# A change to a kernel

A Trainium2 kernel in raw Bass. Each change is traced through the code before it is run; then its result is given, and at the end why.

## The inputs

From the reference program:

~~~python
kernel_name = 'mk_flamingo_gated_d1_seqx_r4_9c292c'
~~~

The reference program's inputs, by name, type and shape:

~~~text
x: float32 [16, 128, 256]
ctx_1024: float32 [16, 128, 256]
mask_BxS2_bk0: bool [16, 128]
g_xattn: float32 [1]
g_ffn: float32 [1]
L0_xattn_Wq: float32 [256, 256]
L0_xattn_bq: float32 [256]
L0_xattn_Wk: float32 [256, 256]
L0_xattn_bk: float32 [256]
L0_xattn_Wo: float32 [256, 256]
L0_xattn_bo: float32 [256]
L0_ffn_weights: float32 [256, 256]
L0_ffn_scale: float32 [256]
L0_ffn_bias: float32 [256]
~~~

## The kernel

This version passes the check below.

~~~python
from contextlib import ExitStack
import concourse.bass as bass
from concourse import mybir
ALU = mybir.AluOpType
ACT = mybir.ActivationFunctionType
AX = mybir.AxisListType
F32 = mybir.dt.float32
F32R = mybir.dt.float32r
U8 = mybir.dt.uint8
P = 128
WARM_UP = 18
EPS = 1e-5
CLIP = 100.0
MASKED = 3.0e38
CEILING = 1.5e38
def gated_xattn_ffn(nc, x, ctx, mask, g_xattn, g_ffn, wq, bq, wk, bk, wo, bo, w_ffn, scale_ffn, bias_ffn, out):
    B, S, D = x.shape
    assert S == P and ctx.shape[1] == P
    DC = D // P
    GB = 2
    G = B // GB
    T = GB * P
    x_rows = x.rearrange("b s d -> s b d")
    ctx_rows = ctx.rearrange("b s d -> s b d")
    out_rows = out.rearrange("b s d -> s b d")
    with ExitStack() as stack:
        def sb(name, shape, dt=F32):
            return stack.enter_context(nc.sbuf_tensor(name, shape, dt))
        def sem(name):
            return stack.enter_context(nc.semaphore(name))
        def bank(name):
            return stack.enter_context(nc.psum_tensor(name, [P, 512], F32))
        xT_bank, cT_bank, k_bank, z_bank = bank("ps_xT"), bank("ps_cT"), bank("ps_K"), bank("ps_Z")
        s_banks, o_bank, f_bank = [bank("ps_S0"), bank("ps_S1")], bank("ps_O"), bank("ps_F")
        by_chunk = lambda b: b[:, :].rearrange("p (c t) -> p c t", c=DC)
        by_row = lambda b: b[:, :].rearrange("p (b d) -> p b d", b=GB)
        ps_xT, ps_cT, ps_K = by_chunk(xT_bank), by_chunk(cT_bank), by_chunk(k_bank)
        ps_Z, ps_O, ps_F = by_row(z_bank), by_row(o_bank), by_row(f_bank)
        ps_wT = by_chunk(f_bank)
        ps_S = [s[:, 0:P] for s in s_banks]
        ps_PT = [s[:, P:2 * P] for s in s_banks]
        x_sb, ctx_sb = sb("x_sb", [P, B, D]), sb("ctx_sb", [P, B, D])
        xb_sb, x1_sb, out_sb = sb("xb_sb", [P, B, D]), sb("x1_sb", [P, B, D]), sb("out_sb", [P, B, D])
        xn = sb("xn", [P, B, D])
        mask_u8, mask_add = sb("mask_u8", [P, B, P], U8), sb("mask_add", [P, B, P])
        bn_x, bn_1 = sb("bn_x", [P, B, 6]), sb("bn_1", [P, B, 6])
        mv_x, mv_1 = sb("mv_x", [P, B, 2]), sb("mv_1", [P, B, 2])
        ve_x, ve_1 = sb("ve_x", [P, B]), sb("ve_1", [P, B])
        mr_x, nmr_x = sb("mr_x", [P, B]), sb("nmr_x", [P, B])
        rstd_x, rstd_1 = sb("rstd_x", [P, B]), sb("rstd_1", [P, B])
        smin, psum_p, recip_p = sb("smin", [P, B]), sb("psum_p", [P, B]), sb("recip_p", [P, B])
        xT = sb("xT", [P, 2, DC, T])
        cT_hi, cT_lo = sb("cT_hi", [P, 2, DC, T], F32R), sb("cT_lo", [P, 2, DC, T], F32R)
        K_sb = sb("K_sb", [P, 2, DC, T])
        Z_sb = sb("Z_sb", [P, 2, GB, D])
        t_sb, p_sb, PT_sb = sb("t_sb", [P, 2, GB, P]), sb("p_sb", [P, 2, GB, P]), sb("PT_sb", [P, 2, GB, P])
        x1T_hi, x1T_lo = sb("x1T_hi", [P, 2, DC, T], F32R), sb("x1T_lo", [P, 2, DC, T], F32R)
        y_scaled, y_biased, y_clip = (sb(n, [P, 2, GB, D]) for n in ("y_scaled", "y_biased", "y_clip"))
        wq_sb, wk_sb, wo_sb = sb("wq_sb", [P, DC, D]), sb("wk_sb", [P, DC, D]), sb("wo_sb", [P, DC, D])
        wq_neg = sb("wq_neg", [P, DC, D])
        w_sb, w_sign2, w_mid = sb("w_sb", [P, DC, D]), sb("w_sign2", [P, DC, D]), sb("w_mid", [P, DC, D])
        wqk_hi, wqk_lo = sb("wqk_hi", [P, DC, D], F32R), sb("wqk_lo", [P, DC, D], F32R)
        woT_hi, woT_lo = sb("woT_hi", [P, DC, D], F32R), sb("woT_lo", [P, DC, D], F32R)
        wT = sb("wT", [P, DC, D], F32R)
        wq_sum, wq_off, w_sum, w_mean = (sb(n, [P, DC]) for n in ("wq_sum", "wq_off", "w_sum", "w_mean"))
        vec_rows = sb("vec_rows", [2 * DC, P])
        bq_mean, bk_col, u_col = sb("bq_mean", [P, DC]), sb("bk_col", [P, DC]), sb("u_col", [P, DC])
        bo_sb, bo_g = sb("bo_sb", [P, D]), sb("bo_g", [P, D])
        scale_sb, scale_g = sb("scale_sb", [P, D]), sb("scale_g", [P, D])
        bias_sb, bias_g = sb("bias_sb", [P, 1, D]), sb("bias_g", [P, 1, D])
        gates, tanh_g = sb("gates", [P, 2]), sb("tanh_g", [P, 2])
        lim_pos, lim = sb("lim_pos", [P, 1]), sb("lim", [P, 2])
        ident, minus_half = sb("ident", [P, P]), sb("minus_half", [P, GB])
        ps_vec, ps_u = o_bank[:, 0:2 * DC], o_bank[:, 16:16 + DC]
        x_loaded, ctx_loaded = [sem(f"x_loaded{g}") for g in range(G)], [sem(f"ctx_loaded{g}") for g in range(G)]
        wq_loaded, wk_loaded, vecs_loaded, wo_loaded, w_loaded = (
            sem(n) for n in ("wq_loaded", "wk_loaded", "vecs_loaded", "wo_loaded", "w_loaded"))
        gates_loaded, bo_loaded, scale_loaded, bias_loaded, mask_loaded, stored = (
            sem(n) for n in ("gates_loaded", "bo_loaded", "scale_loaded", "bias_loaded", "mask_loaded", "stored"))
        zeroed, ident_ready, half_ready, mask_ready, tanh_ready = (
            sem(n) for n in ("zeroed", "ident_ready", "half_ready", "mask_ready", "tanh_ready"))
        bo_g_ready, affine_ready, lim_pos_ready, lim_ready = (
            sem(n) for n in ("bo_g_ready", "affine_ready", "lim_pos_ready", "lim_ready"))
        wq_sum_ready, ps_vec_ready, bq_ready, bk_ready, wq_off_ready, wq_neg_ready = (
            sem(n) for n in ("wq_sum_ready", "ps_vec_ready", "bq_ready", "bk_ready", "wq_off_ready", "wq_neg_ready"))
        ps_wqk_ready, wqk_hi_ready, wqk_lo_ready, ps_u_ready, u_ready = (
            sem(n) for n in ("ps_wqk_ready", "wqk_hi_ready", "wqk_lo_ready", "ps_u_ready", "u_ready"))
        ps_woT_ready, woT_hi_ready, woT_lo_ready = (sem(n) for n in ("ps_woT_ready", "woT_hi_ready", "woT_lo_ready"))
        sign2_ready, w_sum_ready, w_mean_ready, w_mid_ready, ps_wT_ready, wT_ready = (
            sem(n) for n in ("sign2_ready", "w_sum_ready", "w_mean_ready", "w_mid_ready", "ps_wT_ready", "wT_ready"))
        xT_prod, cT_prod, K_prod, Z_prod, S_prod, PT_prod, O_prod, x1T_prod, F_prod = (
            sem(n) for n in ("xT_prod", "cT_prod", "K_prod", "Z_prod", "S_prod", "PT_prod", "O_prod", "x1T_prod", "F_prod"))
        bn_x_done, mv_x_done, ve_x_done, rstd_x_done, mr_x_done, nmr_x_done, xn_done, xb_done = (
            sem(n) for n in ("bn_x_done", "mv_x_done", "ve_x_done", "rstd_x_done", "mr_x_done", "nmr_x_done", "xn_done",
                             "xb_done"))
        bn_1_done, mv_1_done, ve_1_done, rstd_1_done = (
            sem(n) for n in ("bn_1_done", "mv_1_done", "ve_1_done", "rstd_1_done"))
        xT_done, cT_hi_done, cT_lo_done, K_done, Z_done = (
            sem(n) for n in ("xT_done", "cT_hi_done", "cT_lo_done", "K_done", "Z_done"))
        t_done, p_done, PT_done, recip_done, x1_done = (
            sem(n) for n in ("t_done", "p_done", "PT_done", "recip_done", "x1_done"))
        x1T_hi_done, x1T_lo_done, scaled_done, biased_done, clip_done, out_done = (
            sem(n) for n in ("x1T_hi_done", "x1T_lo_done", "scaled_done", "biased_done", "clip_done", "out_done"))
        rows = lambda g: slice(g * GB, (g + 1) * GB)
        block = stack.enter_context(nc.Block())
        @block.sync
        def _(sp):
            def load_x(g):
                sp.dma_start(x_sb[:, rows(g), :], x_rows[:, rows(g), :]).then_inc(x_loaded[g], 16)
            def load_ctx(g):
                sp.dma_start(ctx_sb[:, rows(g), :], ctx_rows[:, rows(g), :]).then_inc(ctx_loaded[g], 16)
            sp.dma_start(wq_sb[:], wq.rearrange("(c p) d -> p c d", p=P)).then_inc(wq_loaded, 16)
            load_ctx(0)
            load_x(0)
            load_x(1)
            load_ctx(1)
            sp.dma_start(mask_u8[:], mask.rearrange("(o b) k -> o b k", o=1).to_broadcast([P, B, P])
                         ).then_inc(mask_loaded, 16)
            sp.dma_start(w_sb[:], w_ffn.rearrange("(c p) d -> p c d", p=P)).then_inc(w_loaded, 16)
            sp.dma_start(bo_sb[:], bo.rearrange("(o d) -> o d", o=1).to_broadcast([P, D])).then_inc(bo_loaded, 16)
            sp.dma_start(scale_sb[:], scale_ffn.rearrange("(o d) -> o d", o=1).to_broadcast([P, D])
                         ).then_inc(scale_loaded, 16)
            sp.dma_start(bias_sb[:, 0, :], bias_ffn.rearrange("(o d) -> o d", o=1).to_broadcast([P, D])
                         ).then_inc(bias_loaded, 16)
            for g in range(2, G):
                load_x(g)
                load_ctx(g)
            for g in range(G):
                sp.wait_ge(out_done, g + 1)
                sp.dma_start(out_rows[:, rows(g), :], out_sb[:, rows(g), :]).then_inc(stored, 16)
            sp.wait_ge(stored, 16 * G)
        @block.scalar
        def _(act):
            act.dma_start(wk_sb[:], wk.rearrange("(c p) d -> p c d", p=P)).then_inc(wk_loaded, 16)
            for k, v in enumerate((bq, bk)):
                act.dma_start(vec_rows[k * DC:(k + 1) * DC, :], v.rearrange("(c p) -> c p", p=P)).then_inc(vecs_loaded, 16)
            act.dma_start(wo_sb[:], wo.rearrange("(c p) d -> p c d", p=P)).then_inc(wo_loaded, 16)
            def evict_cT_hi(g):
                act.wait_ge(cT_prod, g + 1)
                nc.scalar.copy(cT_hi[:, g % 2], ps_cT).then_inc(cT_hi_done, 1)
            def normalise_x(g):
                act.wait_ge(nmr_x_done, g + 1)
                for b in range(GB):
                    r = g * GB + b
                    nc.scalar.activation(xn[:, r], x_sb[:, r], ACT.Identity, scale=rstd_x[:, r:r + 1],
                                         bias=nmr_x[:, r:r + 1]).then_inc(xn_done, 1)
            def evict_xT(g):
                act.wait_ge(xT_prod, g + 1)
                nc.scalar.copy(xT[:, g % 2], ps_xT).then_inc(xT_done, 1)
            def evict_K(g):
                act.wait_ge(K_prod, g + 1)
                for m in range(DC):
                    nc.scalar.activation(K_sb[:, g % 2, m], ps_K[:, m], ACT.Identity, bias=u_col[:, m:m + 1]
                                         ).then_inc(K_done, 1)
            def evict_Z(g):
                act.wait_ge(Z_prod, g + 1)
                nc.scalar.copy(Z_sb[:, g % 2], ps_Z).then_inc(Z_done, 1)
            def exp(g):
                for b in range(GB):
                    r = g * GB + b
                    act.wait_ge(t_done, r + 1)
                    nc.scalar.activation(p_sb[:, g % 2, b], t_sb[:, g % 2, b], ACT.Exp, scale=-1.0,
                                         bias=smin[:, r:r + 1], accum_out=psum_p[:, r:r + 1]).then_inc(p_done, 1)
            def evict_PT(g):
                for b in range(GB):
                    act.wait_ge(PT_prod, GB * g + b + 1)
                    nc.scalar.copy(PT_sb[:, g % 2, b], ps_PT[b]).then_inc(PT_done, 1)
            def evict_x1T_hi(g):
                act.wait_ge(x1T_prod, g + 1)
                nc.scalar.copy(x1T_hi[:, g % 2], ps_xT).then_inc(x1T_hi_done, 1)
            evict_cT_hi(0)
            act.wait_ge(gates_loaded, 32)
            nc.scalar.activation(tanh_g[:], gates[:], ACT.Tanh).then_inc(tanh_ready, 1)
            act.wait_ge(ps_wqk_ready, 1)
            nc.scalar.copy(wqk_hi[:], ps_K).then_inc(wqk_hi_ready, 1)
            act.wait_ge(ps_woT_ready, 1)
            act.wait_ge(tanh_ready, 1)
            nc.scalar.activation(woT_hi[:], by_chunk(z_bank), ACT.Identity, scale=tanh_g[:, 0:1]).then_inc(woT_hi_ready, 1)
            normalise_x(0)
            act.wait_ge(u_ready, 1)
            evict_K(0)
            evict_xT(0)
            evict_Z(0)
            for i in range(G + 1):
                if 1 <= i < G:
                    evict_K(i)
                if i >= 1:
                    evict_x1T_hi(i - 1)
                if i + 1 < G:
                    normalise_x(i + 1)
                if 1 <= i < G:
                    evict_Z(i)
                if i < G:
                    exp(i)
                if i + 1 < G:
                    evict_cT_hi(i + 1)
                if i == 0:
                    act.wait_ge(ps_wT_ready, 1)
                    nc.scalar.copy(wT[:], ps_wT).then_inc(wT_ready, 1)
                if i < G:
                    evict_PT(i)
                if i + 1 < G:
                    evict_xT(i + 1)
        @block.gpsimd
        def _(pool):
            nc.gpsimd.memset(ident[:], 0.0).then_inc(zeroed, 1)
            nc.gpsimd.memset(minus_half[:], -0.5).then_inc(half_ready, 1)
            pool.wait_ge(zeroed, 1)
            nc.gpsimd.affine_select(out=ident[:], in_=ident[:], compare_op=ALU.not_equal, fill=1.0, base=0,
                                    pattern=[[-1, P]], channel_multiplier=1).then_inc(ident_ready, 1)
            for k, v in enumerate((g_xattn, g_ffn)):
                pool.dma_start(gates[:, k:k + 1], v.rearrange("(o d) -> o d", o=1).to_broadcast([P, 1])
                               ).then_inc(gates_loaded, 16)
            def norm_of_x(g):
                pool.wait_ge(mv_x_done, GB * (g + 1))
                nc.gpsimd.tensor_scalar(ve_x[:, rows(g)], mv_x[:, rows(g), 1], EPS, None, ALU.add).then_inc(ve_x_done, 1)
                pool.wait_ge(ve_x_done, g + 1)
                nc.gpsimd.tensor_tensor(rstd_x[:, rows(g)], ve_x[:, rows(g)], minus_half[:], ALU.pow).then_inc(rstd_x_done, 1)
                pool.wait_ge(rstd_x_done, g + 1)
                nc.gpsimd.tensor_tensor(mr_x[:, rows(g)], mv_x[:, rows(g), 0], rstd_x[:, rows(g)], ALU.mult).then_inc(mr_x_done, 1)
                pool.wait_ge(mr_x_done, g + 1)
                nc.gpsimd.tensor_scalar(nmr_x[:, rows(g)], mr_x[:, rows(g)], -1.0, 1.0, ALU.mult, ALU.add
                                        ).then_inc(nmr_x_done, 1)
            def rstd_of_x1(g):
                pool.wait_ge(mv_1_done, GB * (g + 1))
                nc.gpsimd.tensor_scalar(ve_1[:, rows(g)], mv_1[:, rows(g), 1], EPS, None, ALU.add).then_inc(ve_1_done, 1)
                pool.wait_ge(ve_1_done, g + 1)
                nc.gpsimd.tensor_tensor(rstd_1[:, rows(g)], ve_1[:, rows(g)], minus_half[:], ALU.pow).then_inc(rstd_1_done, 1)
            def mask_terms(g):
                nc.gpsimd.tensor_scalar(mask_add[:, rows(g)], mask_u8[:, rows(g)], MASKED, 1.0, ALU.mult, ALU.mult
                                        ).then_inc(mask_ready, 1)
            def add_bo(g):
                for b in range(GB):
                    r = g * GB + b
                    nc.gpsimd.tensor_tensor(xb_sb[:, r], x_sb[:, r], bo_g[:], ALU.add).then_inc(xb_done, 1)
            def add_bias(g):
                for b in range(GB):
                    pool.wait_ge(scaled_done, GB * g + b + 1)
                    nc.gpsimd.tensor_tensor(y_biased[:, g % 2, b], y_scaled[:, g % 2, b], bias_g[:, 0], ALU.add
                                            ).then_inc(biased_done, 1)
            pool.wait_ge(half_ready, 1)
            norm_of_x(0)
            pool.wait_ge(mask_loaded, 16)
            mask_terms(0)
            norm_of_x(1)
            pool.wait_ge(tanh_ready, 1)
            pool.wait_ge(bo_loaded, 16)
            nc.gpsimd.tensor_scalar(bo_g[:], bo_sb[:], tanh_g[:, 0:1], 1.0, ALU.mult, ALU.mult).then_inc(bo_g_ready, 1)
            pool.wait_ge(bo_g_ready, 1)
            add_bo(0)
            pool.wait_ge(scale_loaded, 16)
            nc.gpsimd.tensor_scalar(scale_g[:], scale_sb[:], tanh_g[:, 1:2], 1.0, ALU.mult, ALU.mult
                                    ).then_inc(affine_ready, 1)
            pool.wait_ge(bias_loaded, 16)
            nc.gpsimd.tensor_scalar(bias_g[:, 0], bias_sb[:, 0], tanh_g[:, 1:2], 1.0, ALU.mult, ALU.mult
                                    ).then_inc(affine_ready, 1)
            nc.gpsimd.tensor_scalar(lim_pos[:], tanh_g[:, 1:2], CLIP, 1.0, ALU.mult, ALU.mult).then_inc(lim_pos_ready, 1)
            pool.wait_ge(lim_pos_ready, 1)
            nc.gpsimd.tensor_scalar(lim[:, 0:1], tanh_g[:, 1:2], -CLIP, lim_pos[:], ALU.mult, ALU.max).then_inc(lim_ready, 1)
            nc.gpsimd.tensor_scalar(lim[:, 1:2], tanh_g[:, 1:2], -CLIP, lim_pos[:], ALU.mult, ALU.min).then_inc(lim_ready, 1)
            pool.wait_ge(affine_ready, 2)
            for i in range(G + 1):
                if i >= 2:
                    add_bias(i - 2)
                if i >= 1:
                    rstd_of_x1(i - 1)
                if i + 1 < G:
                    mask_terms(i + 1)
                    add_bo(i + 1)
                if i + 2 < G:
                    norm_of_x(i + 2)
        @block.vector
        def _(dve):
            def stats_x(g):
                dve.wait_ge(x_loaded[g], 16)
                for b in range(GB):
                    nc.vector.bn_stats(bn_x[:, g * GB + b], x_sb[:, g * GB + b]).then_inc(bn_x_done, 1)
                for b in range(GB):
                    dve.wait_ge(bn_x_done, GB * g + b + 1)
                    nc.vector.bn_aggr(mv_x[:, g * GB + b], bn_x[:, g * GB + b]).then_inc(mv_x_done, 1)
            def stats_x1(g):
                for b in range(GB):
                    dve.wait_ge(x1_done, GB * g + b + 1)
                    nc.vector.bn_stats(bn_1[:, g * GB + b], x1_sb[:, g * GB + b]).then_inc(bn_1_done, 1)
                for b in range(GB):
                    dve.wait_ge(bn_1_done, GB * g + b + 1)
                    nc.vector.bn_aggr(mv_1[:, g * GB + b], bn_1[:, g * GB + b]).then_inc(mv_1_done, 1)
            def split_cT(g):
                dve.wait_ge(cT_hi_done, g + 1)
                nc.vector.tensor_tensor(cT_lo[:, g % 2], ps_cT, cT_hi[:, g % 2].bitcast(F32), ALU.subtract
                                        ).then_inc(cT_lo_done, 1)
            def split_x1T(g):
                dve.wait_ge(x1T_hi_done, g + 1)
                nc.vector.tensor_tensor(x1T_lo[:, g % 2], ps_xT, x1T_hi[:, g % 2].bitcast(F32), ALU.subtract
                                        ).then_inc(x1T_lo_done, 1)
            def mask_and_min(g):
                dve.wait_ge(mask_ready, g + 1)
                for b in range(GB):
                    r = g * GB + b
                    dve.wait_ge(S_prod, r + 1)
                    nc.vector.tensor_tensor_reduce(t_sb[:, g % 2, b], ps_S[b], mask_add[:, r], 1.0, CEILING,
                                                   ALU.add, ALU.min, smin[:, r:r + 1]).then_inc(t_done, 1)
            def residual(g):
                dve.wait_ge(p_done, GB * (g + 1))
                nc.vector.reciprocal(recip_p[:, rows(g)], psum_p[:, rows(g)]).then_inc(recip_done, 1)
                dve.wait_ge(recip_done, g + 1)
                dve.wait_ge(xb_done, GB * (g + 1))
                dve.wait_ge(O_prod, g + 1)
                for b in range(GB):
                    r = g * GB + b
                    nc.vector.scalar_tensor_tensor(out=x1_sb[:, r], in0=ps_O[:, b], scalar=recip_p[:, r:r + 1],
                                                   in1=xb_sb[:, r], op0=ALU.mult, op1=ALU.add).then_inc(x1_done, 1)
            def scale_y(g):
                if g == 0:
                    dve.wait_ge(affine_ready, 1)
                dve.wait_ge(rstd_1_done, g + 1)
                dve.wait_ge(F_prod, g + 1)
                for b in range(GB):
                    r = g * GB + b
                    nc.vector.scalar_tensor_tensor(out=y_scaled[:, g % 2, b], in0=ps_F[:, b], scalar=rstd_1[:, r:r + 1],
                                                   in1=scale_g[:], op0=ALU.mult, op1=ALU.mult).then_inc(scaled_done, 1)
            def clip_and_add(g):
                if g == 0:
                    dve.wait_ge(lim_ready, 2)
                dve.wait_ge(biased_done, GB * (g + 1))
                nc.vector.tensor_scalar(y_clip[:, g % 2], y_biased[:, g % 2], lim[:, 0:1], lim[:, 1:2], ALU.min, ALU.max
                                        ).then_inc(clip_done, 1)
                dve.wait_ge(clip_done, g + 1)
                nc.vector.tensor_tensor(out_sb[:, rows(g)], y_clip[:, g % 2], x1_sb[:, rows(g)], ALU.add
                                        ).then_inc(out_done, 1)
            dve.wait_ge(wq_loaded, 16)
            nc.vector.tensor_reduce(wq_sum[:], wq_sb[:], AX.X, ALU.add).then_inc(wq_sum_ready, 1)
            dve.wait_ge(ps_vec_ready, 1)
            nc.vector.tensor_scalar(bq_mean[:], ps_vec[:, 0:DC], 1.0 / D, None, ALU.mult).then_inc(bq_ready, 1)
            nc.vector.tensor_copy(bk_col[:], ps_vec[:, DC:2 * DC]).then_inc(bk_ready, 1)
            dve.wait_ge(bq_ready, 1)
            dve.wait_ge(wq_sum_ready, 1)
            nc.vector.scalar_tensor_tensor(out=wq_off[:], in0=wq_sum[:], scalar=1.0 / D, in1=bq_mean[:],
                                           op0=ALU.mult, op1=ALU.subtract).then_inc(wq_off_ready, 1)
            dve.wait_ge(wq_off_ready, 1)
            for c in range(DC):
                nc.vector.tensor_scalar(wq_neg[:, c], wq_sb[:, c], -1.0, wq_off[:, c:c + 1], ALU.mult, ALU.add
                                        ).then_inc(wq_neg_ready, 1)
            split_cT(0)
            stats_x(0)
            dve.wait_ge(wqk_hi_ready, 1)
            nc.vector.tensor_tensor(wqk_lo[:], ps_K, wqk_hi[:].bitcast(F32), ALU.subtract).then_inc(wqk_lo_ready, 1)
            dve.wait_ge(woT_hi_ready, 1)
            nc.vector.scalar_tensor_tensor(out=woT_lo[:], in0=by_chunk(z_bank), scalar=tanh_g[:, 0:1],
                                           in1=woT_hi[:].bitcast(F32), op0=ALU.mult, op1=ALU.subtract
                                           ).then_inc(woT_lo_ready, 1)
            dve.wait_ge(ps_u_ready, 1)
            nc.vector.tensor_copy(u_col[:], ps_u).then_inc(u_ready, 1)
            stats_x(1)
            dve.wait_ge(w_loaded, 16)
            nc.vector.tensor_scalar(w_sign2[:], w_sb[:], 0.0, 2.0, ALU.is_ge, ALU.mult).then_inc(sign2_ready, 1)
            dve.wait_ge(sign2_ready, 1)
            nc.vector.tensor_reduce(w_sum[:], w_sign2[:], AX.X, ALU.add).then_inc(w_sum_ready, 1)
            dve.wait_ge(w_sum_ready, 1)
            nc.vector.tensor_scalar(w_mean[:], w_sum[:], 1.0 / D, None, ALU.mult).then_inc(w_mean_ready, 1)
            dve.wait_ge(w_mean_ready, 1)
            for c in range(DC):
                nc.vector.tensor_scalar(w_mid[:, c], w_sign2[:, c], w_mean[:, c:c + 1], None, ALU.subtract
                                        ).then_inc(w_mid_ready, 1)
            for i in range(G + 1):
                if i >= 1:
                    residual(i - 1)
                    stats_x1(i - 1)
                if i + 2 < G:
                    stats_x(i + 2)
                if i >= 1:
                    split_x1T(i - 1)
                if i < G:
                    mask_and_min(i)
                if i >= 2:
                    clip_and_add(i - 2)
                if i + 1 < G:
                    split_cT(i + 1)
                if i >= 1:
                    scale_y(i - 1)
            for b in range(GB):
                dve.wait_ge(scaled_done, GB * (G - 1) + b + 1)
                nc.vector.tensor_tensor(y_biased[:, (G - 1) % 2, b], y_scaled[:, (G - 1) % 2, b], bias_g[:, 0], ALU.add
                                        ).then_inc(biased_done, 1)
            clip_and_add(G - 1)
        @block.tensor
        def _(pe):
            def transposes(dst, src):
                for b in range(GB):
                    for c in range(DC):
                        last = nc.tensor.transpose(dst[:, c, b * P:(b + 1) * P], src[:, b, c * P:(c + 1) * P], ident[:])
                return last
            def accumulate(dst, pairs):
                for n, (lhsT, rhs) in enumerate(pairs):
                    last = nc.tensor.matmul(dst, lhsT, rhs, start=(n == 0), stop=(n == len(pairs) - 1))
                return last
            def transpose_x(g):
                pe.wait_ge(xn_done, GB * (g + 1))
                if g >= 2:
                    pe.wait_ge(x1T_lo_done, g - 1)
                elif g == 1:
                    pe.wait_ge(xT_done, 1)
                transposes(ps_xT, xn[:, rows(g)]).then_inc(xT_prod, 1)
            def transpose_ctx(g):
                pe.wait_ge(ctx_loaded[g], 16)
                if g >= 1:
                    pe.wait_ge(cT_lo_done, g)
                transposes(ps_cT, ctx_sb[:, rows(g)]).then_inc(cT_prod, 1)
            def transpose_x1(g):
                pe.wait_ge(x1_done, GB * (g + 1))
                pe.wait_ge(xT_done, min(g + 2, G))
                transposes(ps_xT, x1_sb[:, rows(g)]).then_inc(x1T_prod, 1)
            def project_K(g):
                pe.wait_ge(cT_lo_done, g + 1)
                if g >= 1:
                    pe.wait_ge(K_done, DC * g)
                else:
                    pe.wait_ge(wqk_lo_ready, 1)
                for m in range(DC):
                    pairs = []
                    for c in range(DC):
                        w_hi, w_lo = (w[:, c, m * P:(m + 1) * P] for w in (wqk_hi, wqk_lo))
                        pairs += [(w_hi, cT_hi[:, g % 2, c]), (w_hi, cT_lo[:, g % 2, c]), (w_lo, cT_hi[:, g % 2, c])]
                    last = accumulate(ps_K[:, m], pairs)
                last.then_inc(K_prod, 1)
            def project_Z(g):
                pe.wait_ge(cT_lo_done, g + 1)
                if g >= 1:
                    pe.wait_ge(Z_done, g)
                else:
                    pe.wait_ge(woT_lo_ready, 1)
                for b in range(GB):
                    pairs = []
                    for c in range(DC):
                        c_hi, c_lo = (t[:, g % 2, c, b * P:(b + 1) * P] for t in (cT_hi, cT_lo))
                        pairs += [(c_hi, woT_hi[:, c]), (c_hi, woT_lo[:, c]), (c_lo, woT_hi[:, c])]
                    last = accumulate(ps_Z[:, b], pairs)
                last.then_inc(Z_prod, 1)
            def scores(g):
                pe.wait_ge(xT_done, g + 1)
                pe.wait_ge(K_done, DC * (g + 1))
                for b in range(GB):
                    if g >= 1:
                        pe.wait_ge(PT_done, GB * (g - 1) + b + 1)
                    accumulate(ps_S[b], [(xT[:, g % 2, c, b * P:(b + 1) * P], K_sb[:, g % 2, c, b * P:(b + 1) * P])
                                         for c in range(DC)]).then_inc(S_prod, 1)
            def transpose_p(g):
                for b in range(GB):
                    pe.wait_ge(p_done, GB * g + b + 1)
                    nc.tensor.transpose(ps_PT[b], p_sb[:, g % 2, b], ident[:]).then_inc(PT_prod, 1)
            def attend(g):
                pe.wait_ge(Z_done, g + 1)
                if g >= 1:
                    pe.wait_ge(x1_done, GB * g)
                for b in range(GB):
                    pe.wait_ge(PT_done, GB * g + b + 1)
                    last = nc.tensor.matmul(ps_O[:, b], PT_sb[:, g % 2, b], Z_sb[:, g % 2, b], start=True, stop=True)
                last.then_inc(O_prod, 1)
            def ffn(g):
                pe.wait_ge(x1T_lo_done, g + 1)
                if g >= 1:
                    pe.wait_ge(scaled_done, GB * g)
                else:
                    pe.wait_ge(wT_ready, 1)
                for b in range(GB):
                    pairs = []
                    for c in range(DC):
                        pairs += [(t[:, g % 2, c, b * P:(b + 1) * P], wT[:, c]) for t in (x1T_hi, x1T_lo)]
                    last = accumulate(ps_F[:, b], pairs)
                last.then_inc(F_prod, 1)
            pe.wait_ge(ident_ready, 1)
            for _ in range(WARM_UP):
                nc.tensor.transpose(f_bank[:, 0:P], ident[:], ident[:])
            pe.wait_ge(vecs_loaded, 32)
            nc.tensor.transpose(ps_vec, vec_rows[:], ident[0:2 * DC, 0:2 * DC]).then_inc(ps_vec_ready, 1)
            transpose_ctx(0)
            pe.wait_ge(wk_loaded, 16)
            pe.wait_ge(wq_neg_ready, DC)
            for m in range(DC):
                last = accumulate(ps_K[:, m], [(wk_sb[:, e, m * P:(m + 1) * P], wq_neg[:, e]) for e in range(DC)])
            last.then_inc(ps_wqk_ready, 1)
            pe.wait_ge(wo_loaded, 16)
            transposes(by_chunk(z_bank), wo_sb).then_inc(ps_woT_ready, 1)
            pe.wait_ge(bk_ready, 1)
            for m in range(DC):
                last = accumulate(ps_u[:, m:m + 1], [(wq_neg[:, e, m * P:(m + 1) * P], bk_col[:, e:e + 1])
                                                     for e in range(DC)])
            last.then_inc(ps_u_ready, 1)
            project_K(0)
            transpose_x(0)
            project_Z(0)
            for i in range(G + 1):
                if 1 <= i < G:
                    project_K(i)
                if i >= 1:
                    transpose_x1(i - 1)
                if 1 <= i < G:
                    project_Z(i)
                if i < G:
                    scores(i)
                if i + 1 < G:
                    transpose_ctx(i + 1)
                if i >= 1:
                    ffn(i - 1)
                else:
                    pe.wait_ge(w_mid_ready, DC)
                    transposes(ps_wT, w_mid).then_inc(ps_wT_ready, 1)
                if i < G:
                    transpose_p(i)
                if i + 1 < G:
                    transpose_x(i + 1)
                if i < G:
                    attend(i)
_INS = ['x', 'ctx_1024', 'mask_BxS2_bk0', 'g_xattn', 'g_ffn', 'L0_xattn_Wq', 'L0_xattn_bq', 'L0_xattn_Wk', 'L0_xattn_bk',
        'L0_xattn_Wo', 'L0_xattn_bo', 'L0_ffn_weights', 'L0_ffn_scale', 'L0_ffn_bias']
_OUTS = [((16, 128, 256), 'float32')]
def kernel(**inputs):
    import numpy as _np
    import concourse.bacc as _bacc
    from concourse import mybir as _mybir
    from concourse.bass_utils import run_bass_kernel_spmd as _run
    nc = _bacc.Bacc("TRN2", target_bir_lowering=False, num_devices=1)
    arrays, args = {}, []
    for name in _INS:
        a = _np.ascontiguousarray(inputs[name])
        arrays[f"in_{name}_dram"] = a
        args.append(nc.dram_tensor(f"in_{name}_dram", a.shape, _mybir.dt.from_np(a.dtype), kind="ExternalInput").ap())
    for i, (shape, dtype) in enumerate(_OUTS):
        dt = _mybir.dt.from_np(_np.dtype(dtype))
        args.append(nc.dram_tensor(f"out_{i}_dram", shape, dt, kind="ExternalOutput").ap())
    gated_xattn_ffn(nc, *args)
    r = _run(nc, [arrays], core_ids=[0])
    got = tuple(r.results[0][f"out_{i}_dram"] for i in range(len(_OUTS)))
    return got[0]
~~~

## The check

Each version is built for the chip and then run in the instruction-level simulator with its race detector on. The run must end, and the outputs must be finite and agree with the reference within bounds. A version can fail by a data race, a semaphore race, a deadlock, NaN or inf, wrong values, a read of memory that it has not written, or a refusal by the build. The simulator fills memory that was never written with NaN and refuses most reads of bytes that still belong to an earlier tile.

## Change 1, to the kernel above

~~~diff
--- before.py
+++ after.py
@@ -8,7 +8,7 @@
 F32R = mybir.dt.float32r
 U8 = mybir.dt.uint8
 P = 128
-WARM_UP = 18
+WARM_UP = 11
 EPS = 1e-5
 CLIP = 100.0
 MASKED = 3.0e38
@@ -37,6 +37,7 @@
         ps_xT, ps_cT, ps_K = by_chunk(xT_bank), by_chunk(cT_bank), by_chunk(k_bank)
         ps_Z, ps_O, ps_F = by_row(z_bank), by_row(o_bank), by_row(f_bank)
         ps_wT = by_chunk(f_bank)
+        ps_wqk = [s[:, 0:D] for s in s_banks]
         ps_S = [s[:, 0:P] for s in s_banks]
         ps_PT = [s[:, P:2 * P] for s in s_banks]
         x_sb, ctx_sb = sb("x_sb", [P, B, D]), sb("ctx_sb", [P, B, D])
@@ -112,17 +113,22 @@
             sp.dma_start(wq_sb[:], wq.rearrange("(c p) d -> p c d", p=P)).then_inc(wq_loaded, 16)
             load_ctx(0)
             load_x(0)
+            for k, v in enumerate((g_xattn, g_ffn)):
+                sp.dma_start(gates[:, k:k + 1], v.rearrange("(o d) -> o d", o=1).to_broadcast([P, 1])
+                             ).then_inc(gates_loaded, 16)
+            load_ctx(1)
             load_x(1)
-            load_ctx(1)
             sp.dma_start(mask_u8[:], mask.rearrange("(o b) k -> o b k", o=1).to_broadcast([P, B, P])
                          ).then_inc(mask_loaded, 16)
             sp.dma_start(w_sb[:], w_ffn.rearrange("(c p) d -> p c d", p=P)).then_inc(w_loaded, 16)
             sp.dma_start(bo_sb[:], bo.rearrange("(o d) -> o d", o=1).to_broadcast([P, D])).then_inc(bo_loaded, 16)
+            load_x(2)
+            load_ctx(2)
             sp.dma_start(scale_sb[:], scale_ffn.rearrange("(o d) -> o d", o=1).to_broadcast([P, D])
                          ).then_inc(scale_loaded, 16)
             sp.dma_start(bias_sb[:, 0, :], bias_ffn.rearrange("(o d) -> o d", o=1).to_broadcast([P, D])
                          ).then_inc(bias_loaded, 16)
-            for g in range(2, G):
+            for g in range(3, G):
                 load_x(g)
                 load_ctx(g)
             for g in range(G):
@@ -131,9 +137,9 @@
             sp.wait_ge(stored, 16 * G)
         @block.scalar
         def _(act):
-            act.dma_start(wk_sb[:], wk.rearrange("(c p) d -> p c d", p=P)).then_inc(wk_loaded, 16)
             for k, v in enumerate((bq, bk)):
                 act.dma_start(vec_rows[k * DC:(k + 1) * DC, :], v.rearrange("(c p) -> c p", p=P)).then_inc(vecs_loaded, 16)
+            act.dma_start(wk_sb[:], wk.rearrange("(c p) d -> p c d", p=P)).then_inc(wk_loaded, 16)
             act.dma_start(wo_sb[:], wo.rearrange("(c p) d -> p c d", p=P)).then_inc(wo_loaded, 16)
             def evict_cT_hi(g):
                 act.wait_ge(cT_prod, g + 1)
@@ -169,34 +175,36 @@
                 act.wait_ge(x1T_prod, g + 1)
                 nc.scalar.copy(x1T_hi[:, g % 2], ps_xT).then_inc(x1T_hi_done, 1)
             evict_cT_hi(0)
+            for m in range(DC):
+                act.wait_ge(ps_wqk_ready, m + 1)
+                nc.scalar.copy(wqk_hi[:, m], ps_wqk[m]).then_inc(wqk_hi_ready, 1)
             act.wait_ge(gates_loaded, 32)
             nc.scalar.activation(tanh_g[:], gates[:], ACT.Tanh).then_inc(tanh_ready, 1)
-            act.wait_ge(ps_wqk_ready, 1)
-            nc.scalar.copy(wqk_hi[:], ps_K).then_inc(wqk_hi_ready, 1)
             act.wait_ge(ps_woT_ready, 1)
             act.wait_ge(tanh_ready, 1)
             nc.scalar.activation(woT_hi[:], by_chunk(z_bank), ACT.Identity, scale=tanh_g[:, 0:1]).then_inc(woT_hi_ready, 1)
-            normalise_x(0)
             act.wait_ge(u_ready, 1)
             evict_K(0)
             evict_xT(0)
+            evict_cT_hi(1)
+            normalise_x(1)
+            exp(0)
             evict_Z(0)
-            for i in range(G + 1):
-                if 1 <= i < G:
+            act.wait_ge(ps_wT_ready, 1)
+            nc.scalar.copy(wT[:], ps_wT).then_inc(wT_ready, 1)
+            evict_PT(0)
+            evict_xT(1)
+            for i in range(1, G + 1):
+                if i < G:
                     evict_K(i)
-                if i >= 1:
-                    evict_x1T_hi(i - 1)
+                evict_x1T_hi(i - 1)
                 if i + 1 < G:
                     normalise_x(i + 1)
-                if 1 <= i < G:
+                if i < G:
                     evict_Z(i)
-                if i < G:
                     exp(i)
                 if i + 1 < G:
                     evict_cT_hi(i + 1)
-                if i == 0:
-                    act.wait_ge(ps_wT_ready, 1)
-                    nc.scalar.copy(wT[:], ps_wT).then_inc(wT_ready, 1)
                 if i < G:
                     evict_PT(i)
                 if i + 1 < G:
@@ -208,9 +216,6 @@
             pool.wait_ge(zeroed, 1)
             nc.gpsimd.affine_select(out=ident[:], in_=ident[:], compare_op=ALU.not_equal, fill=1.0, base=0,
                                     pattern=[[-1, P]], channel_multiplier=1).then_inc(ident_ready, 1)
-            for k, v in enumerate((g_xattn, g_ffn)):
-                pool.dma_start(gates[:, k:k + 1], v.rearrange("(o d) -> o d", o=1).to_broadcast([P, 1])
-                               ).then_inc(gates_loaded, 16)
             def norm_of_x(g):
                 pool.wait_ge(mv_x_done, GB * (g + 1))
                 nc.gpsimd.tensor_scalar(ve_x[:, rows(g)], mv_x[:, rows(g), 1], EPS, None, ALU.add).then_inc(ve_x_done, 1)
@@ -240,6 +245,10 @@
                                             ).then_inc(biased_done, 1)
             pool.wait_ge(half_ready, 1)
             norm_of_x(0)
+            pool.wait_ge(nmr_x_done, 1)
+            for b in range(GB):
+                nc.gpsimd.tensor_scalar(xn[:, b], x_sb[:, b], rstd_x[:, b:b + 1], nmr_x[:, b:b + 1],
+                                        ALU.mult, ALU.add).then_inc(xn_done, 1)
             pool.wait_ge(mask_loaded, 16)
             mask_terms(0)
             norm_of_x(1)
@@ -341,43 +350,45 @@
             for c in range(DC):
                 nc.vector.tensor_scalar(wq_neg[:, c], wq_sb[:, c], -1.0, wq_off[:, c:c + 1], ALU.mult, ALU.add
                                         ).then_inc(wq_neg_ready, 1)
+            stats_x(0)
             split_cT(0)
-            stats_x(0)
-            dve.wait_ge(wqk_hi_ready, 1)
-            nc.vector.tensor_tensor(wqk_lo[:], ps_K, wqk_hi[:].bitcast(F32), ALU.subtract).then_inc(wqk_lo_ready, 1)
+            for m in range(DC):
+                dve.wait_ge(wqk_hi_ready, m + 1)
+                nc.vector.tensor_tensor(wqk_lo[:, m], ps_wqk[m], wqk_hi[:, m].bitcast(F32), ALU.subtract
+                                        ).then_inc(wqk_lo_ready, 1)
+            dve.wait_ge(ps_u_ready, 1)
+            nc.vector.tensor_copy(u_col[:], ps_u).then_inc(u_ready, 1)
             dve.wait_ge(woT_hi_ready, 1)
             nc.vector.scalar_tensor_tensor(out=woT_lo[:], in0=by_chunk(z_bank), scalar=tanh_g[:, 0:1],
                                            in1=woT_hi[:].bitcast(F32), op0=ALU.mult, op1=ALU.subtract
                                            ).then_inc(woT_lo_ready, 1)
-            dve.wait_ge(ps_u_ready, 1)
-            nc.vector.tensor_copy(u_col[:], ps_u).then_inc(u_ready, 1)
             stats_x(1)
             dve.wait_ge(w_loaded, 16)
             nc.vector.tensor_scalar(w_sign2[:], w_sb[:], 0.0, 2.0, ALU.is_ge, ALU.mult).then_inc(sign2_ready, 1)
             dve.wait_ge(sign2_ready, 1)
             nc.vector.tensor_reduce(w_sum[:], w_sign2[:], AX.X, ALU.add).then_inc(w_sum_ready, 1)
+            mask_and_min(0)
             dve.wait_ge(w_sum_ready, 1)
             nc.vector.tensor_scalar(w_mean[:], w_sum[:], 1.0 / D, None, ALU.mult).then_inc(w_mean_ready, 1)
             dve.wait_ge(w_mean_ready, 1)
             for c in range(DC):
                 nc.vector.tensor_scalar(w_mid[:, c], w_sign2[:, c], w_mean[:, c:c + 1], None, ALU.subtract
                                         ).then_inc(w_mid_ready, 1)
-            for i in range(G + 1):
-                if i >= 1:
-                    residual(i - 1)
-                    stats_x1(i - 1)
+            split_cT(1)
+            stats_x(2)
+            for i in range(1, G + 1):
+                residual(i - 1)
+                stats_x1(i - 1)
                 if i + 2 < G:
                     stats_x(i + 2)
-                if i >= 1:
-                    split_x1T(i - 1)
+                split_x1T(i - 1)
                 if i < G:
                     mask_and_min(i)
                 if i >= 2:
                     clip_and_add(i - 2)
                 if i + 1 < G:
                     split_cT(i + 1)
-                if i >= 1:
-                    scale_y(i - 1)
+                scale_y(i - 1)
             for b in range(GB):
                 dve.wait_ge(scaled_done, GB * (G - 1) + b + 1)
                 nc.vector.tensor_tensor(y_biased[:, (G - 1) % 2, b], y_scaled[:, (G - 1) % 2, b], bias_g[:, 0], ALU.add
@@ -415,7 +426,7 @@
                 if g >= 1:
                     pe.wait_ge(K_done, DC * g)
                 else:
-                    pe.wait_ge(wqk_lo_ready, 1)
+                    pe.wait_ge(wqk_lo_ready, DC)
                 for m in range(DC):
                     pairs = []
                     for c in range(DC):
@@ -470,15 +481,15 @@
                 last.then_inc(F_prod, 1)
             pe.wait_ge(ident_ready, 1)
             for _ in range(WARM_UP):
-                nc.tensor.transpose(f_bank[:, 0:P], ident[:], ident[:])
+                nc.tensor.matmul(f_bank[:, 0:P], ident[:], ident[:], start=True, stop=True)
             pe.wait_ge(vecs_loaded, 32)
             nc.tensor.transpose(ps_vec, vec_rows[:], ident[0:2 * DC, 0:2 * DC]).then_inc(ps_vec_ready, 1)
             transpose_ctx(0)
             pe.wait_ge(wk_loaded, 16)
             pe.wait_ge(wq_neg_ready, DC)
             for m in range(DC):
-                last = accumulate(ps_K[:, m], [(wk_sb[:, e, m * P:(m + 1) * P], wq_neg[:, e]) for e in range(DC)])
-            last.then_inc(ps_wqk_ready, 1)
+                accumulate(ps_wqk[m], [(wk_sb[:, e, m * P:(m + 1) * P], wq_neg[:, e]) for e in range(DC)]
+                           ).then_inc(ps_wqk_ready, 1)
             pe.wait_ge(wo_loaded, 16)
             transposes(by_chunk(z_bank), wo_sb).then_inc(ps_woT_ready, 1)
             pe.wait_ge(bk_ready, 1)
@@ -488,23 +499,25 @@
             last.then_inc(ps_u_ready, 1)
             project_K(0)
             transpose_x(0)
+            transpose_ctx(1)
+            scores(0)
             project_Z(0)
-            for i in range(G + 1):
-                if 1 <= i < G:
+            transpose_x(1)
+            pe.wait_ge(w_mid_ready, DC)
+            transposes(ps_wT, w_mid).then_inc(ps_wT_ready, 1)
+            project_K(1)
+            transpose_p(0)
+            attend(0)
+            for i in range(1, G + 1):
+                if 2 <= i < G:
                     project_K(i)
-                if i >= 1:
-                    transpose_x1(i - 1)
-                if 1 <= i < G:
+                transpose_x1(i - 1)
+                if i < G:
                     project_Z(i)
-                if i < G:
                     scores(i)
                 if i + 1 < G:
                     transpose_ctx(i + 1)
-                if i >= 1:
-                    ffn(i - 1)
-                else:
-                    pe.wait_ge(w_mid_ready, DC)
-                    transposes(ps_wT, w_mid).then_inc(ps_wT_ready, 1)
+                ffn(i - 1)
                 if i < G:
                     transpose_p(i)
                 if i + 1 < G:
~~~

### Trace

1. Inventory, in diff order.
- `WARM_UP` 18 to 11.
- New view `ps_wqk` on columns 0:256 of S0 and S1.
- SP: gates DMAs added, x/ctx loads reordered, group 2 pulled forward, `range(3, G)`.
- ACT: vector DMAs before `wk`; per-chunk `wqk_hi`; tanh after it; `normalise_x(0)` gone; trip 0 written out.
- Pool: gates DMAs gone; xn of group 0 added.
- DVE: `stats_x(0)` before `split_cT(0)`; per-chunk `wqk_lo`; u before `woT_lo`; trip 0 written out.
- PE: wait `wqk_lo_ready` at DC; warm-up by matmul; products into `ps_wqk`; trip 0 written out.

2. Constants: B=16, D=256, DC=2, GB=2, G=8, T=256. `ps_wqk[m]` is [128,256], as is `wqk_hi[:, m]`. Each product fills 1 KiB of its own 2 KiB bank. No SBUF growth.

3. Loads. Is any group missing or loaded twice? Groups 0, 1, 2 are explicit and `range(3, G)` covers 3..7. Each x/ctx group has its own semaphore. Two gates DMAs still total 32, and ACT waits for `gates_loaded, 32`, the full sum. The copy is fp32 to fp32 without a cast, so the SP queue may carry it. `vecs_loaded` still sums to 32 and is waited at 32. That closes the DMA hunks.

4. Warm-up. `matmul(f_bank[:, 0:P], ident, ident, start=True, stop=True)` has fp32 operands written before `ident_ready`, output in PSUM. Nobody reads these columns before `transposes(ps_wT, w_mid)` overwrites them on the same engine, where matmuls complete in program order.

5. Weight product. PE writes S0, increments to 1, writes S1, increments to 2. ACT waits `m + 1` and copies bank m; DVE waits `wqk_hi_ready, m + 1` and subtracts. Could PE writing S1 collide with ACT reading S0? Those are separate banks, and ACT on S1 beside DVE on S0 is also disjoint. Within a bank, ACT's copy completes before DVE's read. The increments ride on the last matmul of each group.

6. Does `scores(0)` overwrite S0 or S1 while `wqk_lo` is still being formed? PE's `project_K(0)` waits `wqk_lo_ready, DC` = 2, before `scores(0)` in PE order. Both DVE reads are finished by then. `k_bank` is now first written by `project_K(0)` and has no earlier reader.

7. Pool's xn. `tensor_scalar(xn[:, b], x_sb[:, b], rstd_x[:, b:b+1], nmr_x[:, b:b+1], mult, add)` is all SBUF, with two fp32 [P,1] scalars. Rstd completed behind `rstd_x_done`, nmr behind `nmr_x_done, 1`. x_sb has no direct wait here, but Pool waited `mv_x_done` 2, and DVE's stats followed `x_loaded[0]`. The value x·rstd+nmr is what Identity with scale and bias gave, apart from rounding. Slots b=0,1 are rows 0,1, the whole group.

8. `xn_done` now has two incrementers. Can ACT's increments satisfy PE's wait for 2? ACT reaches `normalise_x(1)` only after `evict_xT(0)`, which waits `xT_prod, 1`; PE produces that after its `xn_done` wait of 2. So Pool supplies 1,2 and ACT 3,4; `transpose_x(1)` waits 4. ACT's next pair (5,6) follows `evict_x1T_hi(0)`, later on PE than `transpose_x(1)`. The counts are unambiguous.

9. Start-up progress, PE against the others.
- `ps_vec` lets DVE form wq_neg. PE then makes both products, woT and u.
- DVE runs `stats_x(0)` on x_loaded[0], then `split_cT(0)` on ACT's first copy, `wqk_lo`, u, then `woT_lo`.
- ACT's woT_hi needs gates and PE's woT, then it waits `u_ready`. DVE gives u before waiting for `woT_hi_ready`, so no cycle either way.
- `project_K(0)` has cT_lo 1 and wqk_lo 2. `transpose_x(0)` has Pool's xn, which depends only on `stats_x(0)`.
- `transpose_ctx(1)` waits `cT_lo_done, 1`. `scores(0)` waits xT_done 1 and K_done 2, both given by ACT.

10. Rest of trip 0.
- ACT `evict_cT_hi(1)` gets cT_prod 2. `normalise_x(1)` needs `nmr_x_done` 2, from Pool `norm_of_x(1)` after `stats_x(1)`, which DVE reaches after woT_lo.
- `exp(0)` needs t_done, from `mask_and_min(0)`; that needs mask_ready 1 and S_prod 1,2. None needs PE past `scores(0)`.
- PE `project_Z(0)` gets woT_lo. `transpose_x(1)` gets xn_done 4. The wT transposes get w_mid 2, which DVE makes after the mask step.
- `project_K(1)` waits cT_lo 2: DVE `split_cT(1)` follows w_mid, and ACT's copy precedes exp. K_done 2 is already there.
- ACT takes Z, wT, PT(0), xT(1); PE provides each of them without waiting for ACT to take a later one. `attend(0)` gets Z_done 1 and PT_done 1,2.

11. Trip 1: `transpose_x1(0)` waits x1_done 2 and xT_done 2; ACT's `evict_xT(1)` has no later dependency. `project_Z(1)` has cT_lo 2 and Z_done 1. `scores(1)` needs K_done 4, from `evict_K(1)`, whose K_prod 2 already came. `transpose_ctx(2)` needs cT_lo 2. `ffn(0)` needs x1T_lo 1 and wT. Nothing circular.

12. Middle and last trips. At i=2 PE's `if 2 <= i < G` resumes project_K at 2, with 0 and 1 done. DVE did `stats_x(2)` early and takes 3 at i=1. At i=8 the guards leave x1T(7), ffn(7), residual(7), scale_y(7) and clip(6), among others, as before. Each stage runs exactly once per group.

13. Early accesses and two-slot buffers. Does ctx(1) overwrite bank cT under group 0's readers? `cT_lo_done, 1` covers DVE, and ACT came before it. Group 1's cT uses slot 1, leaving slot 0 for `project_Z(0)`; slot 0 is rewritten only after cT_prod 3, past both projections on PE. xT slot 0 is rewritten after `transpose_x(2)`, beyond `scores(0)`; K slot 0 after `project_K(2)`.

14. PSUM sharing. `transpose_p(0)` writes S_b after p_done b+1, which follows DVE's read of that bank. `scores(1)` waits PT_done b+1. `attend(0)` overwrites o_bank: the u read finished, since K_done came behind ACT's `u_ready` wait. z_bank: `project_Z(0)` waits `woT_lo_ready`. f_bank: `ffn(0)` waits `wT_ready`. The early `project_K(1)` waits `K_done, 2`, so ACT has left k_bank.

15. Weighing: every stage keeps its single run and its guard, and no cycle or unordered pair was found. The riskiest access is `scores(0)` overwriting S0/S1 after the weight product, closed by `pe.wait_ge(wqk_lo_ready, DC)`; next is the shared `xn_done`, closed by ACT's wait on `xT_prod, 1`. The forecast is a pass.

Verdict before the run: it passes the check (chance of passing: 93 in 100).

### Result

The version passed the check. It also gave the right result on a Trainium2 chip.

## Why change 1 passed

A near version failed with a data race:

~~~text
PsumBankConflict: PSUM bank conflict (core 0): Activation READ(ps_K) and the earlier PE WRITE(ps_K) both use PSUM bank 2, partitions 0-31, and nothing orders them: the earlier instruction is PE instruction #20 and engine Activation is only synchronized with PE instructions through #18.
Prior Instruction I-840 :  PE Matmult out=[dt.float32@ps_K_set+256:[[512, 128], [1, 256]]] in=[dt.float32@wq_neg_set+256:[[512, 128], [1, 256]], dt.float32@wk_sb_set+384:[[512, 128], [1, 128]]] start_tensor_calc=False stop_tensor_calc=True tile_size=(128, 128) tile_position=(0, 0)  update:S[ps_wqk_ready]++1
[cut]
~~~

From that version to this one:

~~~diff
--- before.py
+++ after.py
@@ -38,4 +38,5 @@
         ps_Z, ps_O, ps_F = by_row(z_bank), by_row(o_bank), by_row(f_bank)
         ps_wT = by_chunk(f_bank)
+        ps_wqk = [s[:, 0:D] for s in s_banks]
         ps_S = [s[:, 0:P] for s in s_banks]
         ps_PT = [s[:, P:2 * P] for s in s_banks]
@@ -154,6 +155,6 @@
                 nc.scalar.copy(xT[:, g % 2], ps_xT).then_inc(xT_done, 1)
             def evict_K(g):
+                act.wait_ge(K_prod, g + 1)
                 for m in range(DC):
-                    act.wait_ge(K_prod, DC * g + m + 1)
                     nc.scalar.activation(K_sb[:, g % 2, m], ps_K[:, m], ACT.Identity, bias=u_col[:, m:m + 1]
                                          ).then_inc(K_done, 1)
@@ -177,5 +178,5 @@
             for m in range(DC):
                 act.wait_ge(ps_wqk_ready, m + 1)
-                nc.scalar.copy(wqk_hi[:, m], ps_K[:, m]).then_inc(wqk_hi_ready, 1)
+                nc.scalar.copy(wqk_hi[:, m], ps_wqk[m]).then_inc(wqk_hi_ready, 1)
             act.wait_ge(gates_loaded, 32)
             nc.scalar.activation(tanh_g[:], gates[:], ACT.Tanh).then_inc(tanh_ready, 1)
@@ -354,5 +355,5 @@
             for m in range(DC):
                 dve.wait_ge(wqk_hi_ready, m + 1)
-                nc.vector.tensor_tensor(wqk_lo[:, m], ps_K[:, m], wqk_hi[:, m].bitcast(F32), ALU.subtract
+                nc.vector.tensor_tensor(wqk_lo[:, m], ps_wqk[m], wqk_hi[:, m].bitcast(F32), ALU.subtract
                                         ).then_inc(wqk_lo_ready, 1)
             dve.wait_ge(ps_u_ready, 1)
@@ -432,5 +433,6 @@
                         w_hi, w_lo = (w[:, c, m * P:(m + 1) * P] for w in (wqk_hi, wqk_lo))
                         pairs += [(w_hi, cT_hi[:, g % 2, c]), (w_hi, cT_lo[:, g % 2, c]), (w_lo, cT_hi[:, g % 2, c])]
-                    accumulate(ps_K[:, m], pairs).then_inc(K_prod, 1)
+                    last = accumulate(ps_K[:, m], pairs)
+                last.then_inc(K_prod, 1)
             def project_Z(g):
                 pe.wait_ge(cT_lo_done, g + 1)
@@ -487,5 +489,5 @@
             pe.wait_ge(wq_neg_ready, DC)
             for m in range(DC):
-                accumulate(ps_K[:, m], [(wk_sb[:, e, m * P:(m + 1) * P], wq_neg[:, e]) for e in range(DC)]
+                accumulate(ps_wqk[m], [(wk_sb[:, e, m * P:(m + 1) * P], wq_neg[:, e]) for e in range(DC)]
                            ).then_inc(ps_wqk_ready, 1)
             pe.wait_ge(wo_loaded, 16)
~~~

The change hands over the weight product one chunk at a time: PE increments `ps_wqk_ready` after each `accumulate(ps_wqk[m], ...)`, and ACT starts at `m + 1`. So PE may be writing chunk 1 while ACT reads chunk 0. What keeps this legal is `ps_wqk = [s[:, 0:D] for s in s_banks]`: the two chunks lie in two different PSUM banks.

The near version kept both chunks in `ps_K`, one 2 KiB bank (2 x 256 fp32), with the same per-chunk waits. Its message names a PE write at `ps_K_set+256`, chunk 1, carrying `update:S[ps_wqk_ready]++1`, against an Activation read of `ps_K` known to be ordered only through PE #18, while the write is #20. PE #18 is the last matmul of chunk 0 (11 warm-up matmuls, 1 vector transpose and 4 ctx transposes come before the four product matmuls, #17 to #20), so the reader is the copy of `ps_K[:, 0]`, which had waited only for the first increment. The rule, from the PSUM skill page and the message alike, is that two engines must be ordered per bank and quadrant, whatever the columns.

The near version also split `K_prod` per chunk over the same bank; this one waits `K_prod, g + 1` after the last chunk. In the kernel before the change, one increment after both chunks protected `ps_K`. Reuse of S0 and S1 by `scores(0)` is held back by `pe.wait_ge(wqk_lo_ready, DC)`.

The trace in hindsight. The forecast was right. Step 5 decided it: "Those are separate banks" is exactly what the near version lacked; step 6 adds that both DVE reads end before `scores(0)`. Recounted: chunks of 1 KiB, `wqk_lo_ready` reaching 2, `xn_done` 2 from Pool and then 4 after ACT, all correct. The pass agrees with step 8 on the shared `xn_done`, with steps 9 to 11 on the absence of a cycle, and with step 14 on the early `project_K(1)`. Step 14 closes the K bank without naming that `K_prod` stays a single increment per group, the second place where the near version differs.

To carry over. When a PSUM hand-over between engines is split into per-chunk increments, check that the chunks lie in different banks (or quadrants), since disjoint columns of one bank still conflict.
